# A change to a kernel

A Trainium2 kernel in raw Bass. Each change is traced through the code before it is run; then its result is given, and at the end why.

## The inputs

From the reference program:

~~~python
kernel_name = 'mk_xattn_ffn_d1_seqx_r2_d04c1f'
~~~

The reference program's inputs, by name, type and shape:

~~~text
x: float32 [8, 512, 512]
ctx_1024: float32 [8, 77, 512]
mask_BxSxS2_bk1: bool [8, 512, 77]
L0_xattn_W_merge: float32 [512, 512]
L0_xattn_b_merge: float32 [512]
L0_ffn_sim_matrix: float32 [512, 16]
L0_ffn_gates: float32 [16]
L0_ffn_q_proj: float32 [16, 512, 64]
L0_ffn_k_proj: float32 [16, 512, 64]
L0_ffn_v_proj: float32 [16, 512, 64]
L0_ffn_o_proj: float32 [16, 64, 512]
~~~

## The kernel

This version passes the check below. Parts that the changes do not touch are left out, as marked.

~~~python
from contextlib import ExitStack
import concourse.bass as bass
from concourse import mybir
ALU = mybir.AluOpType
ACT = mybir.ActivationFunctionType
AX = mybir.AxisListType
F32 = mybir.dt.float32
F32R = mybir.dt.float32r
U8 = mybir.dt.uint8
U32 = mybir.dt.uint32
P = 128
NEG_INF = -1.0e9
CAUSAL_FILL = -1.0e30
LN_EPS = 1e-5
NORM_FLOOR = 1e-12
HEAD_SCALE = 0.125
# ... lines 17 to 44 left out
GATES_1_SLOT, GATES_3_SLOT = 0, 1
ADD_AT = {0: (), 1: (0, 1), 2: (2,), 3: (3,), 4: (4,), 5: (5,), 6: (6,), 7: (7,)}
SUM_SLOT, NORM_SLOT, H_T_SLOT = 2, 4, 6
# ... lines 48 to 54 left out
SCORE_4_SLOT, ATT_4_SLOT = 3, 4
# ... lines 56 to 59 left out
class Seq:
# ... lines 61 to 65 left out
    def now(self):
        return self.base + self.k
# ... lines 68 to 79 left out
def cross_attention_then_experts_kernel(nc, x, x_t, ctx_in, mask, merge_t, bias, sim, gates, w_qkv, w_o, out):
    B, S, D = x.shape
    C = ctx_in.shape[1]
    E = sim.shape[1]
    DH = w_qkv.shape[2] // E // 3
    TILES = S // P
    KC = D // P
    Q3 = 3 * DH
# ... lines 88 to 92 left out
    N_TILES = B * TILES
# ... lines 94 to 99 left out
    with whole:
        def sb(name, shape, dt=F32):
            return whole.enter_context(nc.sbuf_tensor(name, shape, dt))
        def ps(name):
            return whole.enter_context(nc.psum_tensor(name, [P, 512], F32))
        def sem(name):
            return whole.enter_context(nc.semaphore(name))
# ... lines 107 to 138 left out
        neg_half = sb("neg_half", [P, TILES])
        eps = sb("eps", [P, 1])
# ... lines 141 to 144 left out
        room = sb("room", [P, C])
        att = pair("att", [P, TILES, CP])
        merge = pair("merge", [P, D])
# ... lines 148 to 155 left out
        X2 = sb("X2", [P, D])
        H = sb("H", [P, D])
        hT = [(sb(f"hT{p}_hi", [P, D], F32R), hT_lo_over[p]) for p in range(2)]
        acc = [sb(f"acc{k}", [P, Q3]) for k in range(2)]
        nat = [sb(f"nat{p}", [P, 5 * DH]) for p in range(2)]
        kT_lo = sb("kT_lo", [P, S], F32R)
        probs = [sb(f"probs{p}", [P, S]) for p in range(2)]
# ... lines 163 to 168 left out
        resid = [sb(f"resid{p}", [P, D]) for p in range(2)]
        RW = sb("RW", [P, TILES, E])
        stats = sb("b_stats", [P, 6])
        mv = sb("b_mv", [P, 2])
        pow_tmp = sb("pow_tmp", [P, 2])
        pow_out = [sb(f"pow_out{p}", [P, 2]) for p in range(2)]
# ... lines 175 to 180 left out
        top = sb("top", [P, 8])
        top_at = sb("top_at", [P, 8], U32)
        spare = sb("spare", [P, 2])
        gate_bias = sb("gate_bias", [P, 1])
# ... lines 185 to 190 stand in the diff
        x_first = [X2[:], resid[0][:], resid[1][:], spare_wo[:, 6, :], spare_wo[:, 5, :]]
        xt_first = [XT[0][:], XT[1][:], probs[0][:], probs[1][:], spare_wo[:, 4, :]]
        x_next, xt_next = spare_wo[:, 7, :], probs[0][:]
        merge_first = ([mixedT[n // 2][:, n % 2 * 2:n % 2 * 2 + 2, :].rearrange("p c l -> p (c l)") for n in range(4)],
# ... lines 195 to 202 left out
        psQ = [ps(f"psQ{k}") for k in range(4)]
# ... lines 204 to 232 left out
        ctx_raw_in, ctx_dumped, centred = sem("ctx_raw_in"), sem("ctx_dumped"), sem("centred")
        merge_in, G_part, G_hi, G_lo = sem("merge_in"), sem("G_part"), sem("G_hi"), sem("G_lo")
        cs_in, cs_hi, cs_lo = sem("cs_in"), sem("cs_hi"), sem("cs_lo")
# ... lines 236 to 242 stand in the diff
        qkv_summed, expert_added = sem("qkv_summed"), sem("expert_added")
        nat_ready = sem("nat_ready")
        v_hi, v_lo = sem("v_hi"), sem("v_lo")
# ... lines 246 to 248 left out
        mix_hi, mix_lo, mix_used = sem("mix_hi"), sem("mix_lo"), sem("mix_used")
        st_gates = sem("st_gates")
        spread_in, last_in = sem("spread_in"), [sem(f"last_in{u}") for u in range(4)]
        mix_made = sem("mix_made")
        even_projected, y_ready = sem("even_projected"), sem("y_ready")
        gate_in_ready, gate_exp_ready, rw_ready = sem("gate_in_ready"), sem("gate_exp_ready"), sem("rw_ready")
        own_done = sem("own_done")
        MOVES, HIS, OWN_STEPS = 24, 14, 4 * (3 + 5) + 4
        LOOP = B - 4
        PLACED = 32
        def bodies(eng, body, seqs):
            body(0, True, False)
            body(1, True, True)
            with eng.Fori(0, LOOP) as n:
# ... lines 263 to 270 left out
        def is_first(b):
            return isinstance(b, int) and b == 0
        def live(n, limit_n):
            return not isinstance(n, int) or n < limit_n
        def first_tile(b, j):
            return is_first(b) and j == 0
        def is_whole(t1):
            return isinstance(t1, int) and t1 < WHOLE
        def job_lists(k, b, qkv, lead):
            j, g = divmod(k, PAIRS)
            prepare = qkv and live(TILES * b + j + 1, N_TILES)
            cross = qkv and live(TILES * b + j + X1_LEAD, N_TILES)
            own = k >= LEAD
            return j, g, prepare, cross, (qkv if own else lead), (b if own else b - 1)
        def first_col(g):
            return E if g == 0 else 0
        def last_batch(ab):
            return isinstance(ab, int) and ab == B - 1
# ... lines 289 to 297 left out
        def bank_jobs(k, b, qkv, lead):
            j, g, prepare, cross, attn, ab = job_lists(k, b, qkv, lead)
            return (["probs"] * (attn and job(PROBS_T_AT, k, b) is not None)
                    + ["score"] * (is_first(b) and k == SCORE_4_SLOT)
                    + ["sum"] * (prepare and g == SUM_SLOT)
                    + ["score"] * (cross and g == X1_SCORE_SLOT and not first_tile(b, j))
                    + ["h"] * (prepare and g == H_T_SLOT)
                    + ["score"] * (first_tile(b, j) and g == H_T_SLOT)
                    + ["qk"] * (tile_copies(k, b, qkv, lead) is not None)
# ... lines 307 to 329 left out
        with nc.Block() as block:
            @block.sync
            def _(sp):
                moves = Seq()
                sp.dma_start(ctx_first[0], ctx_in[0]).then_inc(ld_ctx[0], 16)
                for n in range(TILES):
# ... lines 336 to 338 left out
                    if n == 1:
                        sp.dma_start(bias_f, bias).then_inc(ld_bias, 16)
                        sp.dma_start(sim_f, sim.rearrange("(c p) e -> p c e", p=P)).then_inc(ld_sim, 16)
                for n in range(TILES):
                    sp.dma_start(merge_raw[:, n, :], merge_t[:, n * D:(n + 1) * D]).then_inc(ld_merge[n], 16)
# ... lines 344 to 350 left out
                def keep_x2(t):
                    sp.wait_ge(stats_ready, t + 1)
                    sp.dma_start(row(x2_dram, t), X2[:]).then_inc(st_x2, 16)
                def load_x2(t):
                    sp.wait_ge(st_x2, 16 * t)
                    sp.wait_ge(h_ready, t)
                    sp.dma_start(X2[:], row(x, t)).then_inc(x2_in, 16)
                def load_x1(t1, q, h_moved):
                    sp.wait_ge(moved, h_moved)
                    sp.dma_start(H[:], row(x, t1)).then_inc(x1_in, 16)
# ... lines 361 to 368 left out
                def store_gates(b, h, gates_moved):
                    gate = gates_dram[bass.ds(b, 1), h].rearrange("a e l -> (a e) l")
                    sp.wait_ge(moved_lo, gates_moved)
# ... lines 372 to 419 left out
                def body(b, qkv, lead):
                    for k in range(SLOTS):
                        j, g, prepare, cross, attn, ab = job_lists(k, b, qkv, lead)
# ... lines 423 to 435 left out
                        if prepare and g == SUM_SLOT + 1:
# ... lines 437 to 442 left out
                        if prepare and g == NORM_SLOT + 1 and live(t + 2, N_TILES):
                            load_x2(t + 2)
                        if is_first(b) and qkv and k in WO_LOAD_AT:
# ... lines 446 to 448 left out
                        if is_first(b) and qkv and k == 9:
# ... lines 450 to 458 left out
                        if attn and job(STORE_Y_AT, k, b) is not None:
# ... lines 460 to 470 left out
            def _(pool):
# ... lines 472 to 475 left out
                pool.memset(neg_half[:], -0.5).then_inc(pool_init, 1)
                pool.memset(eps[:], LN_EPS).then_inc(pool_init, 1)
                pool.memset(half_e, -0.5).then_inc(pool_init, 1)
                pool.wait_ge(pool_init, 5)
                def limits(t1, q, p):
                    pool.drain()
                    pool.tensor_scalar(room[:], MASK[:, q, :], -1.0, -3.0e38, ALU.add, ALU.mult)
                    pool.drain()
                    pool.tensor_scalar(limit[p][:], room[:], NEG_INF, None, ALU.add).then_inc(limit_ready, 1)
                def x1_power(t1, p):
# ... lines 486 to 494 stand in the diff
                    pool.tensor_tensor(pow_out[p][:, 0:1], pow_tmp[:, 0:1], neg_half[:, 0:1], ALU.pow
                                       ).then_inc(pow_done, 1)
                    if padded:
                        pool.tensor_scalar(pow_tmp[:, 1:2], mv[:, 1:2], float(D), None, ALU.mult)
                    pool.drain()
                    for _ in range(2):
                        pool.tensor_tensor(pow_tmp[:, 1:2], pow_tmp[:, 1:2], pow_out[p][:, 0:1], ALU.mult)
                        pool.drain()
                    pool.tensor_scalar(pow_tmp[:, 1:2], pow_tmp[:, 1:2], NORM_FLOOR ** 2, None, ALU.max)
                    pool.drain()
                    pool.tensor_tensor(pow_out[p][:, 1:2], pow_tmp[:, 1:2], neg_half[:, 0:1], ALU.pow
                                       ).then_inc(norm_done, 1)
                pool.wait_ge(ld_mask, 16)
                for n in range(TILES):
                    if n >= 2:
                        pool.wait_ge(x1_max_ready, n - 1)
                    limits(n, n, n % 2)
                    x1_power(n, n % 2)
                    if n == 1:
                        pool.wait_ge(ld_sim, 16)
                        pool.tensor_tensor(sim_sq, sim_f, sim_f, ALU.mult)
                        for width in (2, 1):
                            pool.drain()
                            last = pool.tensor_tensor(sim_sq[:, 0:width, :], sim_sq[:, 0:width, :],
                                                      sim_sq[:, width:2 * width, :], ALU.add)
# ... lines 520 to 527 left out
                limits(TILES, TILES, 0)
                x1_power(TILES, 0)
                powers(0, 0, padded=True)
# ... lines 531 to 533 left out
                                   base=0, pattern=[[-1, P]], channel_multiplier=1).then_inc(pool_init, 1)
                def body(b, qkv, lead):
                    for k in range(SLOTS):
                        j, g, prepare, cross, attn, ab = job_lists(k, b, qkv, lead)
# ... lines 538 to 553 stand in the diff
                moves = Seq()
                def centre(src, dump, n):
                    act.activation(dump, src, ACT.Copy, scale=-1.0 / D, accum_out=ctx_mean[:, 0:1]).then_inc(ctx_dumped, 1)
                    act.wait_ge(ctx_dumped, n + 1)
                    act.activation(src, src, ACT.Identity, bias=ctx_mean[:, 0:1]).then_inc(centred, 1)
                def copy_whole_ctx():
                    for c in (0, 2):
                        act.wait_ge(moved, moves.step())
                        act.activation(ctx_f[0][:, c:c + 2, 0:C], ctx_bank(psT[moves.bank()]), ACT.Copy
                                       ).then_inc(moved_lo, 1)
                def copy_ctx(chunks=(0, 2), whole=None):
                    for c in chunks:
                        act.wait_ge(moved, moves.step())
                        if whole is not None:
                            act.activation(whole[:, c:c + 2, 0:C], ctx_bank(psT[moves.bank()]), ACT.Copy
                                           ).then_inc(whole_ctx, 1)
                        act.activation(ctxT[:, c:c + 2, 0, 0:C], ctx_bank(psT[moves.bank()]), ACT.Copy
                                       ).then_inc(moved_hi, 1)
                def copy_rows(p):
                    act.wait_ge(moved, moves.step())
                    act.activation(hT[p][0][:], psT[moves.bank()][:], ACT.Copy).then_inc(moved_hi, 1)
                def turned_high(t1, p):
                    act.wait_ge(xt_in, 16 * (t1 - X1_LEAD + 1))
                    act.activation(hT[p][0][:], XT[p][:], ACT.Copy).then_inc(xt_hi, 1)
                def x1_exp(t1, p):
                    act.wait_ge(x1_max_ready, t1 + 1)
                    act.activation(sc[p][:], sc[p][:], ACT.Exp, bias=x1_max[p][:, 0:1], accum_out=x1_sum[p][:]
                                   ).then_inc(x1_exp_done, 1)
                def x1_high(t1, q, p, batch):
                    act.wait_ge(x1_inv_ready, t1 + 1)
                    if q == 0 and not is_first(batch):
                        act.wait_ge(G_part, TILES * batch)
                    act.activation(att[0][:, q, 0:C], sc[p][:], ACT.Copy, scale=x1_inv[p][:, 0:1]).then_inc(att_hi, 1)
                def slice_high(t):
                    act.wait_ge(cs_in, 16 * (t + 1))
                    act.activation(cs[0][0:C, :], cs_raw[0:C, :], ACT.Copy).then_inc(cs_hi, 1)
                def w_high(g):
                    act.wait_ge(ld_w[g], 16)
                    act.activation(Wv[0][:, :, w_cols(g)], W_raw[:, :, w_cols(g)], ACT.Copy).then_inc(w_hi, 1)
                def merge_high(n):
                    act.wait_ge(ld_merge[n], 16)
                    act.activation(merge_first[0][n], merge_raw[:, n, :], ACT.Copy).then_inc(merge_hi, 1)
                def G_high(n):
                    act.wait_ge(G_part, TILES * (n + 1))
                    act.activation(G[0][0:C, :], psO[0:C, :], ACT.Copy).then_inc(G_hi, 1)
                def load_spread(b, h):
# ... lines 600 to 602 left out
                    if not is_first(b) or h:
# ... lines 604 to 615 left out
                act.activation(bias_hi, bias_f, ACT.Copy).then_inc(bias_made, 1)
# ... lines 617 to 633 left out
                act.activation(gate_e, gate_e, ACT.Exp, scale=-1.0).then_inc(gate_e_made, 1)
# ... lines 635 to 641 left out
                act.activation(simn[0], sim_f, ACT.Copy).then_inc(sim_hi, 1)
# ... lines 643 to 651 left out
                def body(b, qkv, lead):
                    for k in range(SLOTS):
                        j, g, prepare, cross, attn, ab = job_lists(k, b, qkv, lead)
                        t = TILES * b + j
                        t1, p1, q1 = t + X1_LEAD, (j + 1) % 2, (j + 1) % TILES
                        if qkv and is_first(b) and k == SCORE_4_SLOT:
                            moves.step()
                        if qkv and is_first(b) and k == PAIRS:
                            act.wait_ge(pool_init, 8)
                            act.activation(ident_r[:], ident[:], ACT.Copy).then_inc(const_ready, 1)
                            act.activation(causal_r[:], causal_f, ACT.Copy).then_inc(const_ready, 1)
                        if qkv and is_first(b) and k in WO_AT:
                            n = WO_AT[k]
                            act.wait_ge(ld_wo[2 * n // OC], 16)
                            act.activation(Wo[0][:, n, :], Wo_raw[:, n, :], ACT.Copy).then_inc(wo_hi, 1)
                        if qkv and k == SPREAD_SLOT:
                            load_spread(b, 0)
                        if attn and job(SCALE_AT, k, b) is not None:
                            i = job(SCALE_AT, k, b)
                            rows = probs[i % 2][:, 0:(i + 1) * P]
                            act.wait_ge(inv_made, TILES * ab + i + 1)
                            act.activation(rows, rows, ACT.Copy, scale=p_inv[i % 2][:, 0:1]).then_inc(probs_scaled, 1)
                        if attn and job(PROBS_T_AT, k, b) is not None:
                            i = job(PROBS_T_AT, k, b)
                            act.wait_ge(moved, moves.step())
                            if not is_first(ab) or i >= 2:
                                act.wait_ge(valued, 2 * ab + i // 2)
                            act.activation(keys_of(probsT[i // 2][0], i),
                                           psT[moves.bank()][:, 0:(i + 1) * P].rearrange("p (s l) -> p s l", l=P),
                                           ACT.Copy).then_inc(moved_hi, 1)
                        if cross and g == X1_HIGH_SLOT and not is_whole(t1):
# ... lines 683 to 694 stand in the diff
                            act.wait_ge(moved, moves.step())
                            if not isinstance(b, int) or bt >= 1:
                                act.wait_ge(scored, TILES * bt)
                                act.wait_ge(valued, 2 * bt)
                            src = psT[moves.bank()][:, 0:2 * P].rearrange("p (a s) -> p a s", a=2)
                            act.activation(qkT[:, :, i * P:(i + 1) * P], src, ACT.Copy).then_inc(moved_hi, 1)
                            act.activation(V[0][:, i, :, :], v_twice(i), ACT.Copy).then_inc(v_hi, 1)
                        if qkv and k in GATES_T_AT:
                            moves.step()
                        if qkv and k == CENTRE_AT and live(b + 2, B):
                            act.wait_ge(ctx_raw_in, 16 * (b + 1))
                            centre(ctx_raw[0:C, :], probs[0][0:C, :], b + 2)
# ... lines 707 to 710 left out
                        if attn and job(MIX_AT, k, b) is not None:
# ... lines 712 to 714 left out
                            if not isinstance(m, int) or m >= 2:
                                act.wait_ge(mix_used, m - 1)
                            act.activation(mixedT[0][:, 2 * (u % 2):2 * (u % 2) + 2, :], spread[:, 2 * u:2 * u + 2, :], ACT.Copy
                                           ).then_inc(mix_hi, 1)
                        if attn and job(SCORES_AT, k, b) is not None:
                            i = job(SCORES_AT, k, b)
                            act.wait_ge(neg_max_ready, TILES * ab + i + 1)
                            act.activation(probs[i % 2][:, 0:(i + 1) * P], score_bank(i, ab)[:, 0:(i + 1) * P], ACT.Exp,
                                           bias=neg_mx[i % 2][:, 1:2], scale=HEAD_SCALE,
                                           accum_out=p_sum[i % 2][:]).then_inc(exp_done, 1)
                        if attn and job(VALUES_AT, k, b) is not None:
                            h = job(VALUES_AT, k, b)
                            act.wait_ge(valued, 2 * ab + h + 1)
                            act.activation(attT[:], value_bank(h, ab)[:, 0:2 * P], ACT.Copy).then_inc(attT_out, 1)
                        if qkv and g == GATES_1_SLOT:
# ... lines 730 to 739 stand in the diff
                            x1_high(t1, q1, p1, b + (j + X1_LEAD) // TILES)
                        if qkv and g == SLICE_SLOT and live(t + 2, N_TILES):
                            slice_high(t + 2)
                bodies(act, body, [(moves, MOVES)])
            @block.vector
            def _(dve):
                own, moves, his = Seq(), Seq(), Seq()
                def link(ins):
                    ins.then_inc(own_done, 1)
                    dve.wait_ge(own_done, own.step())
                def lo(dst, cols, dst_hi, view=None):
                    moves.step()
                    bank = psT[moves.bank()]
                    src = bank[:, cols] if view is None else view(bank)
                    dve.wait_ge(moved_hi, his.step())
                    dve.tensor_tensor(dst, src, dst_hi.bitcast(F32), ALU.subtract).then_inc(moved_lo, 1)
                def low_rows(p):
                    lo(hT[p][1][:], slice(0, D), hT[p][0][:])
                def turned_low(t1, p):
                    dve.wait_ge(xt_hi, t1 - WHOLE + 1)
                    dve.tensor_tensor(hT[p][1][:], XT[p][:], hT[p][0][:].bitcast(F32), ALU.subtract).then_inc(xt_lo, 1)
# ... lines 761 to 763 left out
                def x1_moments(t1, p, tile):
                    dve.bn_stats(x1_stats[:], tile)
                    dve.drain()
                    dve.bn_aggr(x1_mv[:], x1_stats[:])
                    dve.drain()
                    if not isinstance(t1, int) or t1 >= 2:
                        dve.wait_ge(x1_scale_ready, t1 - 1)
                    dve.tensor_scalar(x1_var[p][:], x1_mv[:, 1:2], LN_EPS, float(D), ALU.add, ALU.mult
                                      ).then_inc(x1_var_ready, 1)
                def x1_limit(t1, p):
                    dve.wait_ge(moved, moves.step())
                    bank = psT[moves.bank()]
                    if is_whole(t1):
                        dve.wait_ge(x1_scale_ready, t1 + 1)
                        dve.wait_ge(limit_ready, t1 + 1)
                        dve.scalar_tensor_tensor(out=sc[p][:], in0=bank[:, 0:C], scalar=x1_scale[p][:, 0:1],
                                                 in1=limit[p][:], op0=ALU.mult, op1=ALU.min).then_inc(moved_lo, 1)
                    else:
                        dve.tensor_copy(sc[p][:], bank[:, CP:CP + C])
                        dve.drain()
                        dve.tensor_tensor(sc[p][:], bank[:, 0:C], sc[p][:], ALU.add).then_inc(moved_lo, 1)
                        dve.drain()
                        dve.wait_ge(x1_scale_ready, t1 + 1)
                        dve.wait_ge(limit_ready, t1 + 1)
                        dve.scalar_tensor_tensor(out=sc[p][:], in0=sc[p][:], scalar=x1_scale[p][:, 0:1],
                                                 in1=limit[p][:], op0=ALU.mult, op1=ALU.min)
                    dve.drain()
# ... lines 791 to 794 left out
                def x1_low(t1, q, p):
                    dve.wait_ge(att_hi, t1 + 1)
                    dve.scalar_tensor_tensor(out=att[1][:, q, 0:C], in0=sc[p][:], scalar=x1_inv[p][:, 0:1],
                                             in1=att[0][:, q, 0:C].bitcast(F32), op0=ALU.mult, op1=ALU.subtract
                                             ).then_inc(att_lo, 1)
                def slice_low(t):
                    dve.wait_ge(cs_hi, t + 1)
                    dve.tensor_tensor(cs[1][0:C, :], cs_raw[0:C, :], cs[0][0:C, :].bitcast(F32), ALU.subtract
                                      ).then_inc(cs_lo, 1)
                def w_low(g):
                    dve.wait_ge(w_hi, g + 1)
                    cols = w_cols(g)
                    dve.tensor_tensor(Wv[1][:, :, cols], W_raw[:, :, cols], Wv[0][:, :, cols].bitcast(F32),
                                      ALU.subtract).then_inc(w_lo, 1)
                def merge_low(n):
                    dve.wait_ge(merge_hi, n + 1)
                    dve.tensor_tensor(merge_first[1][n], merge_raw[:, n, :], merge_first[0][n].bitcast(F32), ALU.subtract
                                      ).then_inc(merge_lo, 1)
                def G_low(n):
                    dve.wait_ge(G_hi, n + 1)
                    dve.tensor_tensor(G[1][0:C, :], psO[0:C, :], G[0][0:C, :].bitcast(F32), ALU.subtract).then_inc(G_lo, 1)
                def add_x2(t):
                    n = moves.step()
                    dve.wait_ge(moved, n)
                    if t is not None:
                        dve.wait_ge(x2_in, 16 * t)
                    dve.tensor_tensor(X2[:], psT[moves.bank()][:], X2[:], ALU.add).then_inc(moved_lo, 1)
                    return n
                def row_stats(n, padded=False):
                    dve.wait_ge(moved_lo, n)
                    dve.bn_stats(stats[:], X2[:])
                    dve.drain()
                    last = dve.bn_aggr(mv[:], stats[:])
                    if padded:
# ... lines 829 to 838 stand in the diff
                                             in1=neg_sig[:], op0=ALU.mult, op1=ALU.add)
                    dve.drain()
                def gates_1(t):
                    link(dve.max(top[:], logit[:]))
                    dve.tensor_scalar(gate_bias[:], top[:, 0:1], -1.0, 0.0, ALU.mult, ALU.min).then_inc(gate_in_ready, 1)
                    dve.max_index(top_at[:], top[:], logit[:])
                    link(dve.tensor_scalar(none_open[:], top[:, 0:1], 0.0, -1.0, ALU.is_le, ALU.mult))
                    link(dve.tensor_scalar(spare[:], top_at[:, 0:2], -float(E), none_open[:, 0:1], ALU.add, ALU.mult))
                def gates_3(t, j):
                    dve.wait_ge(gate_exp_ready, t + 1)
                    link(dve.scalar_tensor_tensor(out=weight[:], in0=logit[:], scalar=0.0, in1=gate_exp[:],
                                                  op0=ALU.is_gt, op1=ALU.mult))
                    for n in range(2):
                        link(dve.scalar_tensor_tensor(out=weight[:], in0=rev[:], scalar=spare[:, n:n + 1], in1=weight[:],
                                                      op0=ALU.is_equal, op1=ALU.add))
                    link(dve.tensor_reduce(gate_sum[:], weight[:], AX.X, ALU.add))
                    link(dve.reciprocal(gate_inv[:], gate_sum[:]))
                    dve.tensor_scalar(RW[:, j, :], weight[:], gate_inv[:, 0:1], None, ALU.mult).then_inc(rw_ready, 1)
                def add_experts(b, j, g):
                    n = SLOTS * b + PAIRS * j + g
                    dve.wait_ge(qkv_summed, n + 1)
                    if g == 0:
                        dve.wait_ge(rw_ready, TILES * b + j + 1)
                    for e in range(2):
                        src = psQ[g % 4][:, first_col(g) + e * Q3:first_col(g) + (e + 1) * Q3]
                        w = RW[:, j, 2 * g + e:2 * g + e + 1]
                        if g == 0:
                            dve.tensor_scalar(acc[e][:], src, w, None, ALU.mult).then_inc(expert_added, 1)
                        else:
                            dve.wait_ge(expert_added, 2 * n + e - 1)
                            dve.scalar_tensor_tensor(out=acc[e][:], in0=src, scalar=w, in1=acc[e][:],
                                                     op0=ALU.mult, op1=ALU.add).then_inc(expert_added, 1)
                dve.memset(ctxT[:].bitcast(F32), 0.0)
                for part in range(2):
                    dve.memset(att[part][:].bitcast(F32), 0.0)
                dve.memset(cs[0][:].bitcast(F32), 1.0)
                dve.memset(cs[1][:].bitcast(F32), 0.0).then_inc(dve_init, 1)
                dve.wait_ge(pool_init, 5)
                dve.wait_ge(ld_x[0], 16)
# ... lines 878 to 883 left out
                dve.tensor_tensor(bias_lo, bias_f, bias_hi.bitcast(F32), ALU.subtract).then_inc(bias_made, 1)
# ... lines 885 to 908 left out
                link(dve.tensor_scalar(gate_e, gate_e, 1.0, None, ALU.add))
                link(dve.reciprocal(gate_e, gate_e))
                link(dve.tensor_scalar(neg_sig[:], gate_e, -1.0, None, ALU.mult))
                slice_low(0)
                G_low(0)
                dve.wait_ge(sim_rooted, 1)
                for c in range(KC):
                    last = dve.tensor_tensor(sim_f[:, c, :], sim_f[:, c, :], sim_rn, ALU.mult)
# ... lines 917 to 919 left out
                x2_moved = add_x2(None)
                row_stats(x2_moved, padded=True)
                dve.wait_ge(sim_hi, 1)
                dve.tensor_tensor(simn[1], sim_f, simn[0].bitcast(F32), ALU.subtract).then_inc(sim_lo, 1)
                low_ctx()
                normalise(0, 0)
                w_low(0)
# ... lines 927 to 933 stand in the diff
                        t = TILES * b + j
                        tp = j % 2
                        t1, p1, q1 = t + X1_LEAD, (j + 1) % 2, (j + 1) % TILES
                        if attn and job(INVERT_AT, k, b) is not None:
# ... lines 938 to 940 left out
                            if not isinstance(b, int) or a >= 2:
                                dve.wait_ge(probs_scaled, a - 1)
                            dve.reciprocal(p_inv[i % 2][:], p_sum[i % 2][:]).then_inc(inv_made, 1)
                        if qkv and g == GATES_1_SLOT:
                            dve.wait_ge(qkv_summed, SLOTS * b + k + 1)
                            read_logits(t, tp)
                            gates_1(t)
                        if qkv and g == GATES_3_SLOT:
# ... lines 949 to 963 stand in the diff
                            if g == ATT_4_SLOT + 1:
                                x1_low(TILES, 0, 0)
                            if g == ATT_4_SLOT + 2:
                                dve.wait_ge(x1_in, 32)
                                x1_moments(t1, p1, x_next)
                        if is_first(b) and qkv and k == PAIRS + 1:
                            x1_low(X1_LEAD, 1, 1)
                        if qkv and g == PAIRS - 1:
                            dve.wait_ge(expert_added, 2 * (SLOTS * b + k + 1))
                            qk_of = [a[:, 0:2 * DH].rearrange("p (a d) -> p a d", a=2).unsqueeze(2).broadcast_to(
                                [P, 2, 2, DH]) for a in acc]
                            dve.tensor_tensor(nat[tp][:, 0:4 * DH].rearrange("p (a r d) -> p a r d", a=2, r=2),
                                              qk_of[0], qk_of[1], ALU.add).then_inc(nat_ready, 1)
                            dve.tensor_tensor(nat[tp][:, 4 * DH:5 * DH], acc[0][:, 2 * DH:Q3], acc[1][:, 2 * DH:Q3],
                                              ALU.add).then_inc(nat_ready, 1)
                        if qkv and is_first(b) and k in WO_AT:
                            n = WO_AT[k]
                            dve.wait_ge(wo_hi, n + 1)
                            dve.tensor_tensor(Wo[1][:, n, :], Wo_raw[:, n, :], Wo[0][:, n, :].bitcast(F32),
                                              ALU.subtract).then_inc(wo_lo, 1)
                        if attn and job(Y_AT, k, b) is not None:
# ... lines 985 to 991 left out
                            dve.tensor_tensor(resid[i % 2][:], project_banks(i // 2, ab)[i % 2][:], resid[i % 2][:], ALU.add
                                              ).then_inc(y_ready, 1)
                        if attn and job(SCORES_AT, k, b) is not None:
# ... lines 995 to 998 left out
                            dve.tensor_scalar(neg_mx[i % 2][:, 1:2], neg_mx[i % 2][:, 0:1], HEAD_SCALE, None, ALU.mult
                                              ).then_inc(neg_max_ready, 1)
                        if attn and job(PROBS_T_AT, k, b) is not None:
                            i = job(PROBS_T_AT, k, b)
                            lo(keys_of(probsT[i // 2][1], i), None, keys_of(probsT[i // 2][0], i),
                               lambda bank: bank[:, 0:(i + 1) * P].rearrange("p (s l) -> p s l", l=P))
                        if cross and g == X1_HIGH_SLOT and not is_whole(t1):
# ... lines 1006 to 1011 stand in the diff
                            low_rows((j + 1) % 2)
                        n = tile_copies(k, b, qkv, lead)
                        if n is not None:
# ... lines 1015 to 1018 left out
                            dve.tensor_tensor(kT_lo[:, cols], psT[moves.bank()][:, P:2 * P],
                                              qkT[:, 1, cols].bitcast(F32), ALU.subtract)
                            dve.tensor_tensor(qkT[DH:P, 0, cols], psT[moves.bank()][DH:P, 0:P],
                                              qkT[DH:P, 0, cols].bitcast(F32), ALU.subtract).then_inc(moved_lo, 1)
                            dve.wait_ge(v_hi, TILES * bt + n + 1)
                            dve.tensor_tensor(V[1][:, n, :, :], v_twice(n), V[0][:, n, :, :].bitcast(F32),
                                              ALU.subtract).then_inc(v_lo, 1)
                        if qkv and k in GATES_T_AT:
                            n = 2 * b + GATES_T_AT[k]
                            dve.wait_ge(moved, moves.step())
                            if not is_first(b) or GATES_T_AT[k]:
                                dve.wait_ge(st_gates, 16 * n)
                            dve.tensor_copy(gatesT[:], psT[moves.bank()][0:E, 0:2 * P]).then_inc(moved_lo, 1)
# ... lines 1032 to 1035 left out
                        if attn and job(MIX_LO_AT, k, b) is not None:
                            h, u = job(MIX_LO_AT, k, b)
                            dve.wait_ge(mix_hi, 2 * TILES * ab + 4 * h + u + 1)
                            dve.tensor_tensor(mixedT[1][:, 2 * (u % 2):2 * (u % 2) + 2, :], spread[:, 2 * u:2 * u + 2, :],
                                              mixedT[0][:, 2 * (u % 2):2 * (u % 2) + 2, :].bitcast(F32), ALU.subtract
                                              ).then_inc(mix_lo, 1)
                        if attn and job(MIX_AT, k, b) is not None:
# ... lines 1043 to 1045 left out
                            else:
                                dve.wait_ge(spread_in, 32 * (2 * ab + h + 1))
                            dve.wait_ge(attT_out, 2 * ab + h + 1)
                            pair_of = spread[:, 2 * u:2 * u + 2, :]
# ... lines 1050 to 1063 stand in the diff
                            slice_low(t + 2)
                bodies(dve, body, [(own, OWN_STEPS), (moves, MOVES), (his, HIS)])
            @block.tensor
            def _(pe):
                moves, his = Seq(), Seq()
                def next_bank(ready, value, has_high=True):
# ... lines 1070 to 1072 left out
                    if not isinstance(n, int) or n >= 3:
                        pe.wait_ge(moved_lo, n - 2)
# ... lines 1075 to 1081 left out
                def move_ctx(tile, n, chunks=(0, 2)):
                    for c in chunks:
                        bank = ctx_bank(next_bank(centred, n + 1, has_high=not (isinstance(n, int) and n == 0)))
# ... lines 1085 to 1096 left out
                def x1_whole_score(n):
# ... lines 1098 to 1103 left out
                    if n == 0:
                        pe.wait_ge(moved_lo, 2)
# ... lines 1106 to 1122 left out
                def keep_busy(turns):
                    for _ in range(turns):
                        pe.transpose(psQ[3][:, 0:P], ident[:], ident[:])
# ... lines 1126 to 1143 left out
                move_rows(H, h_ready, 1)
                keep_busy(BUSY["rows"])
                since_h, since_qk = [0], [0]
                def body(b, qkv, lead):
                    qk_moved = {2: moves.now() - since_qk[0]}
                    probs_moved = {}
                    for k in range(SLOTS):
                        j, g, prepare, cross, attn, ab = job_lists(k, b, qkv, lead)
                        t = TILES * b + j
                        tp = j % 2
                        if qkv:
                            n = SLOTS * b + k
                            if k == 0:
                                pe.wait_ge(moved_lo, moves.now() - since_h[0])
                            elif g == 0:
                                pe.wait_ge(moved_lo, h_moved)
                            if is_first(b) and k == 0:
                                pe.wait_ge(sim_lo, 1)
                            if is_first(b) and k < PAIRS:
                                pe.wait_ge(w_lo, k + 1)
                            if not isinstance(b, int) or n >= 4:
                                pe.wait_ge(expert_added, 2 * (n - 3))
                            for c in range(KC):
                                for m, (a, w) in enumerate(products(hT[tp], Wv)):
                                    last = pe.matmul(psQ[g % 4][:, 0:first_col(g) + PW], a[:, c * P:(c + 1) * P],
                                                     w[:, c, E + g * PW - first_col(g):E + (g + 1) * PW],
                                                     start=(c == 0 and m == 0), stop=(c == KC - 1 and m == 2))
                            last.then_inc(qkv_summed, 1)
                        if attn and job(PROBS_T_AT, k, b) is not None:
                            i = job(PROBS_T_AT, k, b)
                            bank = next_bank(probs_scaled, TILES * ab + i + 1)
                            for s in range(i + 1):
                                last = pe.transpose(bank[:, s * P:(s + 1) * P], probs[i % 2][:, s * P:(s + 1) * P],
                                                    ident[:])
                            last.then_inc(moved, 1)
                            probs_moved[i] = moves.now()
                        if qkv and is_first(b) and k == SCORE_4_SLOT:
                            x1_whole_score(TILES)
                        if prepare and g == SUM_SLOT:
                            sum_x2(t + 1, b + (j + 1) // TILES)
                        if cross and g == X1_SCORE_SLOT and not first_tile(b, j):
                            x1_score(t + X1_LEAD, (j + 1) % 2)
                        if prepare and g == H_T_SLOT:
                            move_rows(H, h_ready, t + 2)
                            h_moved, h_count = moves.now(), moves.k
                        if first_tile(b, j) and g == H_T_SLOT:
                            x1_whole_score(X1_LEAD)
                        i = tile_copies(k, b, qkv, lead)
                        if i is not None:
# ... lines 1193 to 1197 left out
                            qk_moved[i], qk_count = moves.now(), moves.k
                        if qkv and k in GATES_T_AT:
                            h = GATES_T_AT[k]
                            bank = next_bank(rw_ready, TILES * b + 2 * h + 2, has_high=False)
                            for s in range(2):
                                last = pe.transpose(bank[0:E, place(s)], RW[:, 2 * h + s, :], ident[:])
# ... lines 1204 to 1206 left out
                        if attn and job(SCORES_AT, k, b) is not None:
# ... lines 1208 to 1210 left out
                            elif last_batch(ab) and i == 3:
                                pass
                            elif i % 2 == 1:
                                pe.wait_ge(exp_done, TILES * ab + i)
                            elif i == 2 or not is_first(ab):
                                pe.wait_ge(y_ready, TILES * ab + i)
                            pe.wait_ge(moved_lo, qk_moved[i])
# ... lines 1218 to 1228 left out
                        if attn and job(VALUES_AT, k, b) is not None:
                            h = job(VALUES_AT, k, b)
                            pe.wait_ge(exp_done, TILES * ab + 2 * h + 2)
                            pe.wait_ge(moved_lo, probs_moved[2 * h + 1])
# ... lines 1233 to 1250 left out
                        if attn and job(PROJECT_AT, k, b) is not None:
                            h, u, parts = job(PROJECT_AT, k, b)
                            h2 = 2 * ab + h
                            if u == 0 and parts[0] == 0:
                                pe.wait_ge(wo_lo, OC)
                                pe.wait_ge(attT_out, h2 + 1)
                                if h == 0:
                                    pe.wait_ge(G_lo, min(ab + 2, B) if isinstance(ab, int) else ab + 2)
# ... lines 1259 to 1277 left out
def kernel(x, ctx_1024, mask_BxSxS2_bk1, L0_xattn_W_merge, L0_xattn_b_merge, L0_ffn_sim_matrix, L0_ffn_gates,
# ... lines 1279 to 1283 left out
    E, D, DH = L0_ffn_q_proj.shape
# ... lines 1285 to 1287 left out
    qkv = _np.stack([_np.asarray(w) for w in (L0_ffn_q_proj, L0_ffn_k_proj, L0_ffn_v_proj)], 2)
# ... lines 1289 to 1312 left out
~~~

## The check

Each version is built for the chip and then run in the instruction-level simulator with its race detector on. The run must end, and the outputs must be finite and agree with the reference within bounds. A version can fail by a data race, a semaphore race, a deadlock, NaN or inf, wrong values, a read of memory that it has not written, or a refusal by the build. The simulator fills memory that was never written with NaN and refuses most reads of bytes that still belong to an earlier tile.

## Change 1, to the kernel above

~~~diff
--- before.py
+++ after.py
@@ -185,6 +185,8 @@
         none_open = sb("none_open", [P, 1])
         gate_sum = sb("gate_sum", [P, 1])
         gate_inv = sb("gate_inv", [P, 1])
+        row_mean = sb("row_mean", [P, 1])
+        row_sum = sb("row_sum", [P, 1])
         ctx_first = [spare_wo[0:C, n, :] for n in range(2)]
         centre_dump = spare_wo[0:C, 2, :]
         bias_f, bias_lo, bias_hi = spare_wo[0:1, 3, :], merge[1][0:1, :], kT_lo[0:1, :]
@@ -236,7 +238,7 @@
         x2_in, st_x2 = sem("x2_in"), sem("st_x2")
         res_in = [sem(f"res_in{p}") for p in range(2)]
         y_out = [sem(f"y_out{p}") for p in range(2)]
-        stats_ready = sem("stats_ready")
+        stats_ready, mean_made = sem("stats_ready"), sem("mean_made")
         pow_done, norm_done = sem("pow_done"), sem("norm_done")
         h_ready = sem("h_ready")
         moved, moved_hi, moved_lo = sem("moved"), sem("moved_hi"), sem("moved_lo")
@@ -486,9 +488,14 @@
                     pool.wait_ge(x1_var_ready, t1 + 1)
                     pool.tensor_tensor(x1_scale[p][:], x1_var[p][:], neg_half[:, 0:1], ALU.pow
                                        ).then_inc(x1_scale_ready, 1)
-                def powers(t, p, padded=False):
+                def powers(t, p, padded=False, squares=False):
                     pool.wait_ge(stats_ready, t + 1)
-                    if not padded:
+                    if squares:
+                        pool.drain()
+                        pool.tensor_scalar(pow_tmp[:, 0:1], row_sum[:], 1.0 / D, LN_EPS, ALU.mult, ALU.add)
+                        pool.tensor_scalar(pow_tmp[:, 1:2], row_sum[:], 1.0, None, ALU.mult)
+                        pool.drain()
+                    elif not padded:
                         pool.tensor_tensor(pow_tmp[:, 0:1], mv[:, 1:2], eps[:], ALU.add)
                         pool.tensor_scalar(pow_tmp[:, 1:2], mv[:, 1:2], float(D), None, ALU.mult)
                         pool.drain()
@@ -538,16 +545,12 @@
                         t = TILES * b + j
                         t1, p1 = t + X1_LEAD, (j + 1) % 2
                         if prepare and g == SUM_SLOT:
-                            powers(t + 1, (j + 1) % 2, padded=first_tile(b, j))
+                            powers(t + 1, (j + 1) % 2, squares=first_tile(b, j))
                         if cross and g == X1_MOMENTS_SLOT:
                             pool.wait_ge(x1_in, 32 * (t1 - X1_LEAD + 1))
                             pool.wait_ge(x1_max_ready, t1 - 1)
-                            if first_tile(b, j):
-                                limits(t1, (j + 1) % TILES, p1)
-                                x1_power(t1, p1)
-                            else:
-                                x1_power(t1, p1)
-                                limits(t1, (j + 1) % TILES, p1)
+                            limits(t1, (j + 1) % TILES, p1)
+                            x1_power(t1, p1)
                 bodies(pool, body, [])
             @block.scalar
             def _(act):
@@ -683,12 +686,20 @@
                             turned_high(t1, p1)
                         if prepare and g == SUM_SLOT:
                             moves.step()
+                        if first_tile(b, j) and g == SUM_SLOT:
+                            act.wait_ge(moved_lo, moves.now())
+                            act.activation(probs[1][:], X2[:], ACT.Copy, scale=-1.0 / D, accum_out=row_mean[:]
+                                           ).then_inc(mean_made, 1)
+                            act.wait_ge(mean_made, 1)
+                            act.activation(probs[1][:], X2[:], ACT.Square, bias=row_mean[:, 0:1], accum_out=row_sum[:]
+                                           ).then_inc(stats_ready, 1)
                         if cross and g == X1_SCORE_SLOT and not first_tile(b, j):
                             moves.step()
                         if prepare and g == H_T_SLOT:
                             copy_rows((j + 1) % 2)
                         if first_tile(b, j) and g == H_T_SLOT:
                             moves.step()
+                            x1_high(TILES, 0, 0, 1)
                         i = tile_copies(k, b, qkv, lead)
                         if i is not None:
                             bt = b - 1 if k <= LATE_QK else b
@@ -730,10 +741,13 @@
                             act.wait_ge(gate_in_ready, t + 1)
                             act.activation(gate_exp[:], logit[:], ACT.Exp, bias=gate_bias[:, 0:1]
                                            ).then_inc(gate_exp_ready, 1)
+                        if first_tile(b, j) and g == GATES_3_SLOT:
+                            act.wait_ge(rw_ready, 1)
+                            for e in range(2):
+                                act.activation(acc[e][:], psQ[0][:, first_col(0) + e * Q3:first_col(0) + (e + 1) * Q3],
+                                               ACT.Copy, scale=RW[:, 0, e:e + 1]).then_inc(expert_added, 1)
                         if qkv and is_first(b) and k == SCORE_4_SLOT:
                             x1_exp(TILES, 0)
-                        if qkv and is_first(b) and k == ATT_4_SLOT:
-                            x1_high(TILES, 0, 0, 1)
                         if cross and g == (PAIRS - 1 if first_tile(b, j) else X1_SCORE_SLOT):
                             x1_exp(t1, p1)
                         if cross and g == (PAIRS - 1 if first_tile(b, j) else X1_INV_SLOT):
@@ -829,10 +843,10 @@
                         dve.drain()
                         last = dve.tensor_scalar(pow_tmp[:, 0:1], mv[:, 1:2], LN_EPS, None, ALU.add)
                     last.then_inc(stats_ready, 1)
-                def normalise(t, p):
+                def normalise(t, p, neg_mean=None):
                     dve.wait_ge(pow_done, t + 1)
-                    dve.tensor_scalar(H[:], X2[:], mv[:, 0:1], pow_out[p][:, 0:1], ALU.subtract, ALU.mult
-                                      ).then_inc(h_ready, 1)
+                    mean, op = (mv[:, 0:1], ALU.subtract) if neg_mean is None else (neg_mean, ALU.add)
+                    dve.tensor_scalar(H[:], X2[:], mean, pow_out[p][:, 0:1], op, ALU.mult).then_inc(h_ready, 1)
                 def read_logits(t, p):
                     dve.wait_ge(norm_done, t + 1)
                     dve.scalar_tensor_tensor(out=logit[:], in0=psQ[0][:, 0:E], scalar=pow_out[p][:, 1:2],
@@ -927,7 +941,6 @@
                 low_rows(0)
                 for g in range(1, 4):
                     w_low(g)
-                slice_low(1)
                 def body(b, qkv, lead):
                     for k in range(SLOTS):
                         j, g, prepare, cross, attn, ab = job_lists(k, b, qkv, lead)
@@ -949,15 +962,20 @@
                             gates_3(t, j)
                         if first_tile(b, j) and g == PAIRS - 1:
                             x1_limit(t1, p1)
+                        if first_tile(b, j) and g < 2:
+                            w_low(g + 4)
+                        if first_tile(b, j) and g == 1:
+                            slice_low(1)
                         for n in ADD_AT[g] if qkv else []:
-                            add_experts(b, j, n)
+                            if not (first_tile(b, j) and n == 0):
+                                add_experts(b, j, n)
                         if first_tile(b, j):
-                            if g < 3:
+                            if g == 2:
                                 w_low(g + 4)
                             if g == SCORE_4_SLOT:
-                                normalise(1, 1)
                                 x1_limit(TILES, 0)
                                 w_low(PAIRS - 1)
+                                normalise(1, 1, row_mean[:, 0:1])
                             if g == ATT_4_SLOT:
                                 x1_invert(TILES, 0)
                                 low_rows(1)
@@ -1006,6 +1024,8 @@
                             turned_low(t1, p1)
                         if prepare and g == SUM_SLOT:
                             x2_moved = add_x2(t + 1)
+                        if prepare and g == NORM_SLOT and not first_tile(b, j):
+                            normalise(t + 1, 1 - tp)
                         if cross and g == X1_SCORE_SLOT and not first_tile(b, j):
                             x1_limit(t1, p1)
                         if prepare and g == H_T_SLOT and not first_tile(b, j):
@@ -1050,14 +1070,13 @@
                             dve.tensor_tensor(pair_of, pair_of, attT[:].unsqueeze(1).broadcast_to([P, 2, 2 * P]), ALU.mult
                                               ).then_inc(mix_made, 1)
                         if prepare and g == SUM_SLOT:
-                            row_stats(x2_moved, padded=first_tile(b, j))
+                            if not first_tile(b, j):
+                                row_stats(x2_moved)
                         if cross and g == X1_MOMENTS_SLOT and not first_tile(b, j):
                             dve.wait_ge(x1_in, 32 * (t + 1))
                             x1_moments(t1, p1, H[:])
                         if cross and g == (PAIRS - 1 if first_tile(b, j) else X1_INV_SLOT):
                             x1_invert(t1, p1)
-                        if prepare and g == NORM_SLOT and not first_tile(b, j):
-                            normalise(t + 1, 1 - tp)
                         if cross and g == X1_LOW_SLOT and not first_tile(b, j):
                             x1_low(t1, q1, p1)
                         if qkv and g == SLICE_SLOT and live(t + 2, N_TILES):
~~~

### Trace

1. The diff, hunk by hunk.
 - `row_mean`, `row_sum`: new [P,1] SBUF tensors, 4 bytes per partition each. New semaphore `mean_made`.
 - Pool `powers`: a `squares` branch reads `row_sum` and writes both columns of `pow_tmp`. At the first tile it replaces `padded`.
 - Pool at `X1_MOMENTS_SLOT`: `limits` before `x1_power` for every tile.
 - ACT, first tile, slot 2: two activations on `X2` dumping into `probs[1]`. They increment `mean_made`, then `stats_ready`.
 - ACT: `x1_high(TILES, 0, 0, 1)` moves from slot 4 to slot 6.
 - ACT, first tile, slot 1: writes `acc[0]` and `acc[1]` from `psQ[0]`, scaled by `RW`, with two increments of `expert_added`.
 - DVE `normalise`: optional negative mean, operation add.
 - DVE: `slice_low(1)` moves into slot 1, and `w_low(4)`, `w_low(5)` move ahead of the adds. `add_experts` n=0 is skipped for the first tile. `normalise(1, 1, ...)` follows `x1_limit` and `w_low(PAIRS - 1)`.
 - DVE: later `normalise` calls move earlier within the slot, and the first tile's `row_stats` is dropped.

2. Are the statistics numerically right? The Copy with `scale=-1.0 / D` accumulates -mean. Square with that bias accumulates sum((x-mean)^2), which is D·var. Pool forms `row_sum/D + LN_EPS` in column 0 and D·var in column 1, as the unpadded branch does. `normalise` computes (X2 + (-mean))·pow. The values agree. Both activations are SBUF to SBUF, and the bias is a legal [P,1] pointer.

3. Are `row_mean` and `row_sum` written before they are read? ACT waits `mean_made >= 1` between its two activations, so the bias is complete. Pool waits `stats_ready >= 2` for `row_sum`. DVE reads `row_mean` after `pow_done >= 2`, which follows that wait. `X2` is covered by `act.wait_ge(moved_lo, moves.now())`: DVE's `add_x2(1)` supplies that increment.

4. `stats_ready` now has two incrementing engines; can increments swap? DVE posts value 1 before the body. ACT posts value 2 after `add_x2(1)`, whose `moved_lo` DVE issues after waiting through `pow_done >= 1` in `normalise(0, 0)`, itself behind value 1. DVE posts value 3 for tile 2 only after its `normalise(1, ...)` waited `pow_done >= 2`, which Pool gives after `stats_ready >= 2`. The three are chained, so this semaphore is ordered.

5. Does moving `x1_high(TILES, ...)` to slot 6 deadlock? DVE at slot 4 runs `x1_invert(TILES, 0)` and then `low_rows(1)`, which waits for ACT's slot-6 `copy_rows`. ACT issues `copy_rows(1)` and then `x1_high`, whose `x1_inv_ready >= 5` was already given at DVE's slot 4. DVE's slot-5 `x1_low` waits `att_hi >= 5`, given there. PE reaches its slot-6 `move_rows` needing `h_ready >= 2`, from DVE slot 3. Its matmul n=6 needs `expert_added >= 6` and `w_lo >= 7`, both from work up to DVE slot 2. The printed lines form no cycle.

6. `expert_added` at the first tile, by number. DVE slot 0 runs `gates_1`. DVE slot 1 runs `gates_3(0, 0)`, giving `rw_ready` = 1, then `w_low(5)`, `slice_low(1)`, then skips n=0 and runs `add_experts(b, j, 1)`. ACT waits `rw_ready >= 1` and issues two activations: A0 writes `acc[0]` and increments, A1 writes `acc[1]` and increments.

7. In `add_experts` with n=1, DVE waits `qkv_summed >= 2`. For e=0 it executes `dve.wait_ge(expert_added, 2 * n + e - 1)`, which is >= 1. A0 meets it, and `acc[0]` is safe. This wait also puts DVE's `RW` read behind ACT's `rw_ready >= 1`, so losing the g==0 wait leaves that read ordered. DVE then runs D0 on `acc[0]` and increments. For e=1 the wait is >= 2.

8. Which increments can make 2? A0 + A1 is the intended pair. A0 + D0 also gives 2: D0 needs only A0 and `qkv_summed`, and nothing makes D0 wait for A1. In the old code n=0's two increments came from DVE's own queue in front of D0, a strict FIFO by the Trainium skill's PSUM page. Now A1 and D0 are on different engines, which the architecture page says run independently and synchronize only through semaphores.

9. Could another wait order A1 before D0? After `gates_3`, DVE waits `w_hi >= 6`, `cs_hi >= 2`, `qkv_summed >= 2` and `expert_added >= 1`. The ACT instructions giving `w_hi` and `cs_hi` stand in left-out lines. The `act` body prints its slot-1 expert work directly after the gates part, and nothing printed places `w_high(5)` or `slice_high(1)` behind A1. `qkv_summed >= 2` comes from PE slot 1, which has no `expert_added` wait because n=1 is below 4. If A1 did precede those, `expert_added >= 1` would never be binding; no visible line supports that. The question remains open against the code.

10. Consequences. D1 may read `acc[1]` and write it while A1 is still writing. PE has the same ambiguity: matmul n=4 waits `expert_added >= 2 * (4 - 3)` = 2 before writing `psQ[0]`. With A0 + D0 making 2, A1 may still be reading that bank, which the PSUM page names as a collision. So both of these waits, DVE's and PE's, rest on counts that either engine can fill.

11. Remaining places. The dump into `probs[1]` overwrites an early `xt_first` holder; its whole-score uses are before the body, and the ACT wait on the later `moved_lo` count follows them. ACT reading `psQ[0]` while DVE reads `psQ[1]` touches different banks. The later tiles' `normalise` move depends on `X1_MOMENTS_SLOT`, which is left out, so whether it crosses `x1_moments(t1, p1, H[:])` is not decided. `limits` before `x1_power` in Pool needs no DVE result beyond `x1_max_ready`, already waited for, and `x1_var_ready`.

12. Weighing. The statistics path, the two-engine `stats_ready` and the moved `x1_high` hold. The split of `expert_added` does not: the wait for 2 can be met by A1's increment or by D0's, with no order between them. That is present on every schedule as an ambiguity in the semaphore, while actual overlap on `acc[1]` or `psQ[0]` depends on timing. The forecast is a semaphore race on `expert_added`, with a data race on `acc[1]` as the nearest alternative.

Verdict before the run: it fails with a semaphore race (chance of passing: 7 in 100).

### Result

The version failed with a semaphore race.

~~~text
SemaphoreRace: DVE (I-2176) waits for semaphore $188 expert_added >= 2, which can be met by Activation (I-1216) (incremented it to 2) and also by DVE (I-2174) (incremented it to 3): on hardware the wait may pass after either.
~~~

## Trying a fix

Steps 8 and 10 found it: for `expert_added >= 2`, Activation's I-1216 and DVE's I-2174 compete, because DVE's first add waits only for 1. That add must wait for both Activation products; ordering it there also cures PE's wait for 2.

~~~diff
--- before.py
+++ after.py
@@ -880,5 +880,5 @@
                             dve.tensor_scalar(acc[e][:], src, w, None, ALU.mult).then_inc(expert_added, 1)
                         else:
-                            dve.wait_ge(expert_added, 2 * n + e - 1)
+                            dve.wait_ge(expert_added, 2 if first_tile(b, j) and g == 1 else 2 * n + e - 1)
                             dve.scalar_tensor_tensor(out=acc[e][:], in0=src, scalar=w, in1=acc[e][:],
                                                      op0=ALU.mult, op1=ALU.add).then_inc(expert_added, 1)
~~~

DVE's two increments for n=1 now come after a wait that counts both Activation increments, so neither can fill a count of 2 early, for DVE or PE. Activation needs only `rw_ready`, given before that wait, so no cycle shows. The remaining risk is a hidden second fault, chiefly the earlier `normalise` against `x1_moments` on `H`, whose slot is left out; a pass is likelier. Chance of passing: 84 in 100.

The patched version passed the check.

The run confirms that `expert_added` is sound for DVE and PE, and that no second fault showed in `normalise`; the patched version was not run on a chip. The patch cures the fault, giving up the overlap of DVE's e=0 update with the second activation. "must wait for both" is too strong: separate semaphores would also serve. "needs only `rw_ready`" leaves out slot 0's `gate_in_ready`, which DVE gives earlier. The `act` body is printed only in part, so that nothing else holds back the second activation rests on the pass.

## Why change 1 failed

For a wait for at least a count, an increment it does not count is safe when ordered after the wait, or after the increments counted; the message rests on this. The Trainium skill's architecture page says engines synchronize only through semaphores. Before the change, DVE's own queue ordered these increments. No printed line orders the second activation before DVE's e=1 update, so a chip could add onto unfinished `acc[1]` (not run).

The trace in hindsight. The trace's forecast was right. Steps 7 and 8 decided it: thresholds 1 and 2, with two possible sources for the second increment. The result settles step 9's doubt as far as the checker goes: it found no order keeping I-2174's increment from meeting the wait. Step 9 rested on left-out ACT lines. Step 10's overlap on `acc[1]` and its doubt about PE's n=4 wait are possible but not named by the message. In the patched version both are closed by one line, since DVE's first update now follows both activations. Step 11 left the `normalise` move undecided; the pass reports no fault there, but no run tested that hunk alone.

To carry over. When part of a chain of counted increments moves to another engine, check each later threshold on that semaphore for a mix of increments that no order rules out and that reaches it without one of those it is meant to count, in every engine that waits on it.
